# A change to a kernel

A Trainium2 kernel in raw Bass. Each change is traced through the code before it is run; then its result is given, and at the end why.

## The inputs

From the reference program:

~~~python
kernel_name = 'mk_adaln_ffn_d2_seqx_r8_a4c9dd'
~~~

The reference program's inputs, by name, type and shape:

~~~text
x: float32 [128, 32, 512]
itok_B_78_3631: int32 [128]
itok_B_3_7: int32 [128]
L0_cond_log_dt: float32 [32]
L0_cond_C: float32 [32, 64, 2]
L0_cond_log_A_real: float32 [32, 64]
L0_cond_A_imag: float32 [32, 64]
L0_cond_D: float32 [32]
L0_ffn_base_w: float32 [512, 512]
L0_ffn_base_b: float32 [512]
L0_ffn_A: float32 [64, 512]
L0_ffn_B: float32 [16, 512, 64]
L0_ffn_router_w: float32 [16, 512]
L1_cond_weight: float32 [8, 512, 512]
L1_ffn_weight: float32 [512, 512]
L1_ffn_bias: float32 [512]
L1_ffn_centroids: float32 [64, 512]
L1_ffn_assignments: int32 [512]
~~~

## The kernel

This version passes the check below. Parts that the changes do not touch are left out, as marked.

~~~python
import math
from contextlib import ExitStack
import concourse.bass as bass
from concourse import mybir
P = 128
B, H, L = 128, 32, 512
LB = L // P
NM = 64
E, R = 16, 64
AR = R + E
IDS = 8
C = 64
GH = 4
NG = H // GH
XB = 3
TB = 4
NT = B // TB + IDS - 1
TD = 6
TK = 3
NTD = 40
NS = -(-NT // TD)
# ... lines 22 to 25 left out
FA, FB = 16, 32
KPITCH = L + P
SCALING = 0.5
MAGIC = 1.5 * 2.0 ** 23
TURN = 6.283185
DOTS = 6
NWT = LB + 1
PREP = [("expert", e) for e in range(E)] + [("ffn", k) for k in range(LB)] + [("centroids", 0)]
HW = L // 2 + AR // 2
REC = R + 1
PLACES = B * H + P
NQ = 2
LISTS = E
SB = 4
SLOTS = 80
NBATCH = SLOTS // SB
DL = 8
PTS = 6
NMERGE = LB * IDS
ORDER = (4, 5, 6, 7, 0, 1, 2, 3)
MERGE_BATCH = [2, 3, 5, 6, 8, 9] + list(range(11, 17))
NM2 = len(MERGE_BATCH)
MC_FIRST = 4
# ... lines 49 to 55 left out
MERGE_TILE = [-1] * FRONT + [3 * p for p in MERGE_TRIPLE]
MERGE_TURN = [None] * NM2 + MERGE_TILE
# ... lines 58 to 66 stand in the diff
F32R = mybir.dt.float32r
I32 = mybir.dt.int32
BF16 = mybir.dt.bfloat16
U32 = mybir.dt.uint32
ALU = mybir.AluOpType
ACT = mybir.ActivationFunctionType
AX = mybir.AxisListType.X
def build(nc, x, lengths, adapter_ids, log_dt, ssm_c, log_a_real, a_imag, ssm_d, base_w, base_b,
          lora_a, lora_b, router_w, cond_w, ffn_w, ffn_bias, centroids, assignments, out):
    ctx = ExitStack()
    def sem(name):
        return ctx.enter_context(nc.semaphore(name))
    def alloc(stack, name, shape, dt=F32):
        return stack.enter_context(nc.sbuf_tensor(name, shape, dt))
# ... lines 81 to 84 left out
    rec_dram = nc.dram_tensor("gated_by_expert", (REC_ROWS, REC), F32, kind="Internal").ap()
    with ctx:
# ... lines 87 to 98 left out
        l0 = ExitStack()
# ... lines 100 to 115 left out
        rmax = alloc(l0, "r_max", [P, GH])
        rex = alloc(l0, "r_exp", [P, GH, E])
        rsum = alloc(l0, "r_sum", [P, GH])
        rinv = alloc(l0, "r_inv", [P, GH])
        rprob = alloc(l0, "r_prob", [P, GH, E])
        rtop = alloc(l0, "r_top", [P, NQ, GH])
        rmark = alloc(l0, "r_mark", [P, GH])
        rden = alloc(l0, "r_den", [P, GH])
        rw = alloc(l0, "r_weight", [P, GH, NQ])
        req = alloc(l0, "r_equal", [P, GH, E])
        roh = alloc(l0, "r_onehot", [P, GH, NQ, E], BF16)
        rcomb = alloc(l0, "r_either", [P, GH + 1, E], BF16)
# ... lines 128 to 134 stand in the diff
        ones_b = alloc(l0, "ones_b", [P, P], BF16)
        row_id = alloc(l0, "delta_row_of_head", [P, H, NQ], I32)
        s_n = alloc(l0, "slot_counts", [P, E])
        s_ni = alloc(l0, "slot_counts_i", [P, E], I32)
# ... lines 139 to 148 left out
        s_idle = alloc(l0, "idle_page_of_slot", [P, 1])
        s_page0 = alloc(l0, "slot_page_base", [P, E])
# ... lines 151 to 165 stand in the diff
        wa = [alloc(l0, f"base_a_router_{n}", [P, LB, 2, HW], F32R) for n in ("hi", "lo")]
        xg += [alloc(l0, "x_group_2", [P, GH, L])]
        mask = alloc(l0, "length_mask", [P, LB, B])
        ar = [alloc(l0, f"res_and_logits_{n}", [P, GH, AR]) for n in range(2)]
        y32 = [alloc(l0, f"y_masked_{n}", [P, LB, B]) for n in range(2)]
        d_row = alloc(l0, "skip_of_heads", [1, H * FB])[:, :]
# ... lines 172 to 178 stand in the diff
        k_split = [xg[n + 1][0:FA, :, :].rearrange("a i l -> a (i l)")[:, 0:H * FB].bitcast(F32R)
                   .rearrange("a (h b) -> a h b", h=H) for n in range(2)]
# ... lines 181 to 297 left out
        last = ORDER[-1]
# ... lines 299 to 304 left out
        gl = [xts[n][1][:, :, :].rearrange("p k b -> p (k b)") for n in range(2)]
# ... lines 306 to 308 left out
        accp = [ctx.enter_context(nc.psum_tensor(f"acc{j}", [P, 2, 512], F32)) for j in range(GH // 2)]
        acc = [accp[i // 2][:, i % 2, :] for i in range(GH)]
        wb = [bank(f"work{i}") for i in range(2)]
        bb = [bank(f"bcast{i}") for i in range(2)]
# ... lines 313 to 353 left out
        ar_ev = sem("res_and_logits_evacuated")
        r_sub = sem("logits_shifted")
        r_exp = sem("logits_exp")
        oh_rdy = sem("onehots_ready")
        g_rdy = sem("gated_records_ready")
        pf_ps = sem("places_in_psum")
        p_rdy = sem("places_ready")
        id_rdy = sem("record_rows_ready")
        rt_rdy = sem("row_numbers_ready")
        s_rec = [sem(f"records_stored_{n}") for n in range(2)]
        pr_ps = sem("prepared_in_psum")
        pr_hi = sem("prepared_hi")
# ... lines 366 to 375 stand in the diff
        e_ps = sem("expert_in_psum")
        d_ev = sem("delta_ready")
        s_add = [sem(f"delta_added_{n}") for n in range(DL)]
        b_done = sem("base_added")
        x1_rdy = sem("x1_ready")
# ... lines 381 to 388 left out
        ct_mm = sem("merged_cT_in_psum")
# ... lines 390 to 437 left out
        def turns(buf, t):
            return sum(buf(u) == buf(t) for u in range(t + 1))
        def next_user(buf, t):
            return [u for u in range(t + 1, NT) if buf(u) == buf(t)][0:1]
        def merged(m):
            return ORDER[m // LB], (m + 2 * (m >= NMERGE - LB)) % LB
# ... lines 444 to 450 stand in the diff
            return PTS - 1 if m < 4 else MERGE_BATCH[m - 4] + 5
        def merges_before(b):
            return sum(x < b for x in MERGE_BATCH)
        def mc_before(b):
            return MC_FIRST + sum(x < b for x in MC_BATCH)
        def merges_at(t):
            return [m for m in range(NM2, NMERGE) if MERGE_TURN[m] == t]
        class Chain:
# ... lines 459 to 461 left out
            def after(self, ins, other=None):
                if other is not None:
                    self.others[other.name] = self.others.get(other.name, 0) + 1
                    ins.then_inc(other, 1)
                    self.eng.wait_ge(other, self.others[other.name])
                    return
                self.n += 1
                ins.then_inc(self.s, 1)
                self.eng.wait_ge(self.s, self.base + self.n)
        def load_x(sp, n, i, g):
            sp.dma_start(xg[n][:, i, :], x[:, bass.ds(GH * g + i, 1), :].rearrange("b h l -> b (h l)")
                         ).then_inc(s_x[n], 16)
        hankel = bass.AP(k_dram.tensor, 0, [[1, P], [H * KPITCH, 2], [KPITCH, H], [1, L]])
# ... lines 475 to 483 stand in the diff
            return bass.AP(t.tensor, 0, [[NM, H], [0, 2], [1, NM]])
        @block.sync
        def _(sp):
            sp.dma_start(c_raw, ssm_c).then_inc(s_par, 16)
            sp.dma_start(modes[:, 0, :], twice(log_a_real)).then_inc(s_par, 16)
            sp.dma_start(len_i, bass.AP(lengths.tensor, 0, [[0, P], [1, B]])).then_inc(s_db, 16)
            sp.dma_start(ids_ri, bass.AP(adapter_ids.tensor, 0, [[0, P], [1, B]])).then_inc(s_db, 16)
            sp.dma_start(ids_ci, adapter_ids.rearrange("(b a) -> b a", a=1)).then_inc(s_db, 16)
            sp.dma_start(w_id[:, :, :], base_w.rearrange("(a p) l -> p a l", p=P)).then_inc(s_w0l, 16)
            sp.dma_start(ar_raw[0:R, :], lora_a).then_inc(s_w0l, 16)
            sp.dma_start(ar_raw[R:AR, :], router_w).then_inc(s_w0l, 16)
# ... lines 495 to 501 left out
            sp.dma_start(b0_bc[:, :], bass.AP(base_b.tensor, 0, [[0, P], [1, L]])).then_inc(s_db, 16)
# ... lines 503 to 523 left out
            for g in range(1, NG):
                if g >= NG - 3:
# ... lines 526 to 528 left out
                    sp.dma_start(raw[g - NG + 4], cw[g - NG + 4, :, :, :]).then_inc(s_raw[g - NG + 4], 16)
# ... lines 530 to 538 left out
            sp.dma_start(raw[0], cw[0, :, :, :]).then_inc(s_raw[0], 16)
            def load_raw(e):
# ... lines 541 to 546 stand in the diff
                if m >= 2:
                    sp.wait_ge(cw_lo, m - 1)
                sp.dma_start(w_blk[m % 2], cw[e, :, :, P * k:P * k + P]
                             ).then_inc(s_raw[m % 2], 16)
# ... lines 551 to 565 stand in the diff
                    load_raw(RAW_AFTER[b])
# ... lines 567 to 572 left out
            sp.dma_start(b1_bc[:, :], bass.AP(ffn_bias.tensor, 0, [[0, P], [1, L]])).then_inc(s_db, 16)
# ... lines 574 to 584 left out
            def load_rows(t, to, s):
                sp.dma_start(to, x1_tile[t, :, :]).then_inc(s, 16)
# ... lines 587 to 647 left out
        def _(pool):
# ... lines 649 to 664 left out
            def slot_constants():
# ... lines 666 to 668 left out
                chain.after(g.affine_select(out=tri32, in_=tri32, compare_op=ALU.is_ge, fill=0.0, base=-1,
                                            pattern=[[1, P]], channel_multiplier=-1))
# ... lines 671 to 673 left out
                chain.after(g.tensor_copy(level[:, :], level0[:, :]), rt_rdy)
                chain.after(g.memset(s_tri[:, :, :], 1.0))
                chain.after(g.affine_select(out=s_tri[:, :, :], in_=s_tri[:, :, :], compare_op=ALU.is_ge, fill=0.0,
                                            base=-1, pattern=[[1, E], [-1, E]], channel_multiplier=0), rt_rdy)
# ... lines 678 to 698 stand in the diff
                            channel_multiplier=1), s_sort)
            chain.after(g.memset(tri8, 1.0))
            chain.after(g.affine_select(out=tri8, in_=tri8, compare_op=ALU.is_ge, fill=0.0, base=-1,
                            pattern=[[1, IDS], [-1, IDS]], channel_multiplier=0), s_sort)
# ... lines 703 to 706 left out
            chain.after(g.affine_select(out=quad, in_=quad, compare_op=ALU.is_equal, fill=0.0, base=0,
                            pattern=[[1, TB], [-1, TB], [0, H]], channel_multiplier=0), s_sort)
# ... lines 709 to 716 left out
            def y_low(h):
                pool.wait_ge(y_hi, h + 1)
                g.tensor_tensor(yT[h % 2][1][:, :, :], y32[h % 2][:, :, :], yT[h % 2][0][:, :, :].bitcast(F32),
                                ALU.subtract).then_inc(y_lo, 1)
# ... lines 721 to 727 stand in the diff
                pool.wait_ge(x1_rdy, GH * gr + GH)
                if gr == 0:
                    pool.wait_ge(t_rdy, 1)
# ... lines 731 to 752 stand in the diff
                if h + 1 < H:
# ... lines 754 to 756 left out
                if gr >= 1 and i == 3:
                    store_records(gr - 1, 0, 3)
                if gr >= 2 and i < 2:
# ... lines 760 to 774 stand in the diff
                to_row = pt[b % PTS][:, j, R:REC].bitcast(U32)
                g.indirect_dma_start(d_dram, bass.IndirectOffsetOnAxis(ap=to_row, axis=0), dl[s % DL],
                                     None, bounds_check=last_d, oob_is_err=True).then_inc(s_add[s % DL], 16)
# ... lines 778 to 782 left out
            g.iota(cidx[:, :], [[0, 1]], base=0, channel_multiplier=1, **imprecise).then_inc(s_l1c, 1)
# ... lines 784 to 790 left out
            def store_out(t, src, s):
                g.indirect_dma_start(out_rows, bass.IndirectOffsetOnAxis(ap=slot_row[:, t:t + 1], axis=0),
                                     src, None, bounds_check=last_row, oob_is_err=False).then_inc(s, 16)
# ... lines 794 to 806 left out
        def _(act):
# ... lines 808 to 844 left out
            def u_high(h):
# ... lines 846 to 848 left out
                a.activation(uT[h % 2][0][:, :, :], wb[0][:, :], ACT.Copy).then_inc(u_hi, 1)
# ... lines 850 to 854 left out
            def ar_evac(h):
                gr, i = h // GH, h % GH
                act.wait_ge(b_done, h + 1)
                if gr >= 2 and i == 0:
                    act.wait_ge(g_rdy, gr - 1)
                a.activation(ar[gr % 2][:, i, :].rearrange("p (m c) -> p m c", m=2), accp[h % 2][:, :, L // 2:HW],
                             ACT.Copy).then_inc(ar_ev, 1)
            def prepare_high(t):
                kind, n = PREP[t]
                act.wait_ge(pr_ps, t + 1)
                if kind == "expert":
                    if t == 0:
                        act.wait_ge(s_kst, 96)
                    o = bw[0:R, n, :]
                elif kind == "ffn":
                    o = f_w[0][:, n, :]
# ... lines 871 to 879 stand in the diff
            for h in range(H):
# ... lines 881 to 887 left out
                if 1 <= h <= len(PREP):
# ... lines 889 to 894 stand in the diff
                    act.wait_ge(mc_ps, e - 1)
                a.activation(ctb[e % 2], centroid_bank(e), ACT.Copy).then_inc(ct_ev, 1)
            def centroids_high(e):
                act.wait_ge(mc_ps, e + 1)
                a.activation(mc[:, e, :, 0:C], bb[1][:, 0:LB * C].rearrange("p (k c) -> p k c", k=LB), ACT.Copy
                             ).then_inc(mc_hi, 1)
# ... lines 901 to 913 left out
            def gated_high(b):
                act.wait_ge(tp_ps, b + 1)
                if b >= 2:
                    act.wait_ge(e_ps, SB * (b - 1))
# ... lines 918 to 937 stand in the diff
                if b == 0:
# ... lines 939 to 952 left out
            def x_high(t):
                act.wait_ge(xd_ps, t + 1)
                a.activation(xts[t % 2][0][:, :, :], wb[t % 2][:, :], ACT.Copy).then_inc(xd_hi, 1)
            def dots_exp(st):
                act.wait_ge(dt_sh, st + 1)
# ... lines 958 to 1006 left out
        def _(dve):
# ... lines 1008 to 1061 left out
            chain.after(v.scalar_tensor_tensor(S["gr"], S["gr"], 2.0, S["rden"], ALU.mult, ALU.mult))
# ... lines 1063 to 1174 left out
            def head_out(h):
                gr, i = h // GH, h % GH
                dve.wait_ge(ar_ev, h + 1)
                v.tensor_tensor(xg[gr % XB][:, i, :].rearrange("p (m c) -> p m c", m=2), accp[h % 2][:, :, 0:L // 2],
                                xg[gr % XB][:, i, :].rearrange("p (m c) -> p m c", m=2), ALU.add).then_inc(x1_rdy, 1)
            def prepare_low(t):
# ... lines 1181 to 1184 left out
                if kind == "expert":
                    v.tensor_tensor(bw[R:P, n, :], bb[1][0:R, :], bw[0:R, n, :].bitcast(F32), ALU.subtract
                                    ).then_inc(pr_lo, 1)
                else:
                    v.tensor_tensor(f_w[1][:, n, :], bb[1][:, :], f_w[0][:, n, :].bitcast(F32), ALU.subtract
# ... lines 1190 to 1249 stand in the diff
                ch.after(v.tensor_scalar(s_ni[:, 1:2], s_ni[:, 0:1], IDLE - 1, None, ALU.bitwise_and))
                ch.after(v.tensor_scalar(s_idle[:, :], s_ni[:, 1:2], float(LISTS * PLACES // P), None, ALU.add))
# ... lines 1252 to 1256 left out
            for h in range(H):
                gr, i = h // GH, h % GH
                if h:
# ... lines 1260 to 1265 stand in the diff
                    y_mask(h + 1)
                if h == 0:
# ... lines 1268 to 1270 left out
                    sort_parts()
                if h == 2:
# ... lines 1273 to 1279 stand in the diff
                if 1 <= h <= len(PREP):
# ... lines 1281 to 1301 stand in the diff
            st.after(v.tensor_copy(s_pages[:, :], s_ni[:, :]))
            st.after(v.tensor_tensor(s_pr[:, :, :], s_tri[:, :, :], s_pages[:, :].rearrange("p (o e) -> p o e", o=1)
                                     .broadcast_to([P, E, E]), ALU.mult))
            st.after(v.reduce_sum(s_first[:, :], s_pr[:, :, :], AX))
# ... lines 1306 to 1314 left out
            v.reduce_sum(s_tab[:, :], s_w[:, :, :], AX).then_inc(tb_ev, 1)
            def centroids_low(e):
                dve.wait_ge(mc_hi, e + 1)
                v.tensor_tensor(mc[:, e, :, C:2 * C], bb[1][:, 0:LB * C].rearrange("p (k c) -> p k c", k=LB),
                                mc[:, e, :, 0:C].bitcast(F32), ALU.subtract).then_inc(mc_ev, 1)
            centroids_low(0)
            dve.wait_ge(tb_ps, 1)
            v.tensor_copy(page_row[:, :], wb[0][0:1, 0:P]).then_inc(tb_rdy, 1)
            v.tensor_copy(exp_row[:, :], wb[0][0:1, P:2 * P]).then_inc(tb_rdy, 1)
# ... lines 1324 to 1329 left out
            def delta_out(s):
# ... lines 1331 to 1334 left out
                v.tensor_tensor(dl[s % DL], acc[j], b0_bc[:, :], ALU.add).then_inc(d_ev, 1)
            def split_low(m):
                dve.wait_ge(cw_hi, m + 1)
                v.tensor_tensor(w_sp[m % 2][1][:, :, :], w_blk[m % 2], w_sp[m % 2][0][:, :, :].bitcast(F32),
                                ALU.subtract).then_inc(cw_lo, 1)
            def merged_low(m):
                dve.wait_ge(m_hi, m + 1)
                e, k = merged(m)
                if m == NMERGE - LB:
# ... lines 1344 to 1351 stand in the diff
            for b in range(NBATCH):
                if b + 1 < NBATCH:
# ... lines 1354 to 1365 left out
            def x_low(t):
                dve.wait_ge(xd_hi, t + 1)
                v.tensor_tensor(xts[t % 2][1][:, :, :], wb[t % 2][:, :].rearrange("p (k b) -> p k b", k=LB),
                                xts[t % 2][0][:, :, :].bitcast(F32), ALU.subtract).then_inc(xd_lo, 1)
# ... lines 1370 to 1490 left out
        def _(pe):
# ... lines 1492 to 1537 left out
            def y_conv(h):
# ... lines 1539 to 1549 left out
                last.then_inc(y_ps, 1)
            def prepare(t):
# ... lines 1552 to 1555 left out
                if kind == "expert":
                    pe.wait_ge(s_bl, 64)
                    for a in range(4):
                        last = nc.tensor.transpose(bb[1][0:R, P * a:P * a + P], b_raw[:, a, n, :], ident[:, :])
                elif kind == "ffn":
                    pe.wait_ge(s_fwl, 32)
                    for a in range(4):
                        last = nc.tensor.transpose(bb[1][:, P * a:P * a + P], w_id[:, a, P * n:P * n + P], ident[:, :])
                else:
                    for a in range(LB):
# ... lines 1566 to 1581 stand in the diff
                if h >= 2:
                    pe.wait_ge(x1_rdy, h - 1)
                for a, b in ((0, 0), (0, 1), (1, 0)):
                    for k in range(LB):
                        for m in range(2):
                            last = mm(accp[h % 2][:, m, 0:HW], yT[h % 2][a][:, k, :], wa[b][:, k, m, :],
                                      start=(a == b == k == 0), stop=(a == 1 and k == LB - 1))
                last.then_inc(b_done, 1)
            def sort_tables():
# ... lines 1591 to 1598 left out
                last.then_inc(t_tab, 1)
# ... lines 1600 to 1604 left out
            for h in range(H):
# ... lines 1606 to 1614 left out
                if gr and i == 2:
                    if gr == 1:
                        pe.wait_ge(t_rdy, 5)
                    places(gr - 1)
                base(h)
            def centroids(e, waits=0):
                if e < GH:
# ... lines 1622 to 1633 stand in the diff
            def centroids_back(e):
# ... lines 1635 to 1637 left out
                for k in range(LB):
                    last = mm(bb[1][:, C * k:C * k + C], ctb[e % 2][:, P * k:P * k + P], ident[0:C, 0:C],
                              start=True, stop=True)
                last.then_inc(mc_ps, 1)
            def slot_rows():
# ... lines 1643 to 1652 stand in the diff
                    centroids_back(e - 1)
                if e == 2:
                    slot_rows()
            centroids_back(MC_FIRST - 1)
            def merge_pass(m, n, waits=0):
# ... lines 1658 to 1664 left out
                for o in range(LB):
                    last = mm(merge_bank(m), w_sp[m % 2][a][:, o, :], f_w[b][:, o, :],
                              start=(n == 0 and o == 0), stop=(n == 2 and o == LB - 1))
                if n == 2:
                    last.then_inc(m_ps, 1)
# ... lines 1670 to 1672 left out
            def transpose_gated(b):
                pe.wait_ge(s_pt[b % PTS], 16 * SB * (b // PTS + 1))
                if b >= 2:
                    pe.wait_ge(gl_rdy, b - 1)
                for j in range(SB):
                    last = nc.tensor.transpose(wb[b % 2][0:R, P * j:P * j + P], pt[b % PTS][:, j, 0:R], ident[:, :])
                last.then_inc(tp_ps, 1)
            def experts_of(b):
                return [pe.value_load(exp_row[0:1, s:s + 1], min_val=0, max_val=E - 1)
                        for s in range(SB * b, SB * b + SB)]
# ... lines 1683 to 1689 stand in the diff
                        pe.wait_ge(d_ev, SB * b + j - SB + 1)
                    mm(acc[j], gh[b % 2][:, P * j:P * j + P],
                       bw[:, bass.ds(e, 1), :].rearrange("p e f -> p (e f)"), start=True, stop=False)
                    mm(acc[j], gl[b % 2][:, P * j:P * j + P],
                       bw[:, bass.ds(e, 1), :].rearrange("p e f -> p (e f)"), start=False, stop=True
                       ).then_inc(e_ps, 1)
            pe.wait_ge(tb_rdy, 2)
# ... lines 1697 to 1850 left out
~~~

## The check

Each version is built for the chip and then run in the instruction-level simulator with its race detector on. The run must end, and the outputs must be finite and agree with the reference within bounds. A version can fail by a data race, a semaphore race, a deadlock, NaN or inf, wrong values, a read of memory that it has not written, or a refusal by the build. The simulator fills memory that was never written with NaN and refuses most reads of bytes that still belong to an earlier tile.

## Change 1, to the kernel above

~~~diff
--- before.py
+++ after.py
@@ -58,9 +58,9 @@
 assert len(MERGE_TURN) == NMERGE
 IDLE = 8
 UNUSED = (96, 2000)
-FILLS = [(1, 0), (8, 1), (8, 9)]
-FILL = 17
-SPARES = FILL * P
+SPARES = E * P
+UNITS = [(GH * g, GH) for g in range(NG - 1)] + [(H - 4, 2), (H - 2, 2)]
+NU = len(UNITS)
 D_ROWS = NQ * B * H + SPARES + IDLE * P
 REC_ROWS = LISTS * PLACES + IDLE * P
 F32 = mybir.dt.float32
@@ -128,7 +128,7 @@
         rsum2 = alloc(l0, "r_places_of_experts", [P, GH, E])
         rpos = alloc(l0, "r_place_terms", [P, GH, NQ, E])
         rplace = alloc(l0, "r_places", [P, GH * NQ])
-        place_u = [alloc(l0, f"record_places_{n}", [P, GH * NQ], U32) for n in range(2)]
+        place_u = [alloc(l0, f"record_places_{n}", [P, GH * NQ], U32) for n in range(3)]
         level = alloc(l0, "places_taken", [P, E])
         level0 = alloc(l0, "places_first", [P, E])
         tri = alloc(l0, "tokens_ahead", [P, P], BF16)
@@ -151,15 +151,8 @@
         s_e = alloc(l0, "slot_expert_numbers", [P, E])
         page_row = alloc(l0, "page_of_slot", [1, P], I32)
         exp_row = alloc(l0, "expert_of_slot", [1, P], I32)
-        f_sel = alloc(l0, "list_of_fill", [P, LISTS])
-        f_pr = alloc(l0, "fill_products", [P, LISTS])
-        f_at = alloc(l0, "fill_start", [P, 1])
-        f_i = alloc(l0, "fill_start_i", [P, 2], I32)
-        f_s = alloc(l0, "fill_start_f", [P, 2])
-        f_end = alloc(l0, "fill_end", [P, 1])
-        f_add = alloc(l0, "fill_offset", [P, 1])
-        f_row = alloc(l0, "fill_start_u", [P, len(FILLS)], U32)
-        pad = alloc(l0, "fill_records", [P, FILL, REC])
+        fill_row = alloc(l0, "fill_start", [1, E], I32)
+        pad = alloc(l0, "fill_records", [P, E, REC])
         idle = pad[:, 0:IDLE, :]
         pt = [alloc(l0, f"records_of_slots_{n}", [P, SB, REC])[:, :, :] for n in range(2)]
         alloc(l0, "unused_0", [P, UNUSED[0]])
@@ -172,7 +165,7 @@
         d_at = alloc(l0, "skip_place", [1, FA])[:, :]
         d_in = alloc(l0, "skip_loaded", [1, H])[:, :]
         alloc(l0, "unused_1", [P, UNUSED[1] - H * FB - FA - H])
-        rec = [alloc(l0, f"records_{n}", [P, GH, NQ, REC]) for n in range(2)]
+        rec = [alloc(l0, f"records_{n}", [P, k, NQ, REC]) for n, k in enumerate((GH, GH, 2))]
         b_raw = alloc(l0, "lora_b", [P, 4, E, R])
         sorting = alloc(l0, "sorting", [P, 1864])
         same8 = alloc(l0, "same_adapter", [P, IDS, B])[:, :, :]
@@ -366,10 +359,12 @@
         pr_lo = sem("prepared_lo")
         tb_ev = sem("slot_table_ready")
         tb_ps = sem("slot_rows_in_psum")
-        tb_rdy = sem("slot_rows_and_zero_rows_ready")
+        tb_rdy = sem("slot_rows_ready")
         s_pt = [sem(f"records_loaded_{n}") for n in range(PTS)]
         f_rdy = sem("fill_rows_ready")
         s_fill = sem("records_filled")
+        s_page = sem("list_tails_filled")
+        z_rdy = sem("gated_zero_rows_ready")
         tp_ps = sem("gatedT_in_psum")
         gh_rdy = sem("gatedT_hi")
         gl_rdy = sem("gatedT_lo")
@@ -444,7 +439,7 @@
         def merge_bank(m):
             return bb[m % 2][:, :] if m < NM2 else acc[m % LB]
         def centroid_bank(e):
-            return wb[0][0:C, :] if e == 0 else bb[0][0:C, :]
+            return wb[0][0:C, :] if e == 0 else acc[e - 1][0:C, :] if e < MC_FIRST else bb[0][0:C, :]
         def block_turn(m):
             return m - NM2 - 6 if m < NM2 + FRONT + 4 else MERGE_TURN[m - 4] + 4
         def block_batch(m):
@@ -475,9 +470,24 @@
         def load_hankel(sp, g, i):
             src = hankel[:, :, bass.ds(GH * g + i, 1), :].rearrange("p s h l -> p s (h l)")
             sp.dma_start(sk[i][:, :, :].bitcast(F32), src).then_inc(s_sk[i], 16)
+        def unit_buffer(u):
+            return u % 2 if u < NU - 1 else 2
+        def records_stored(n, u):
+            return 16 * NQ * sum(UNITS[v][1] for v in range(n, u, 2))
+        def fill(eng, e):
+            first = eng.value_load(fill_row[0:1, e:e + 1], min_val=0, max_val=REC_ROWS - P)
+            eng.dma_start(rec_dram[bass.ds(first, P), :], pad[:, e, :]).then_inc(s_page, 16)
+        def records_ready(eng):
+            eng.wait_ge(s_fill, 16)
+            eng.wait_ge(s_page, 16 * E)
+            for n in range(2):
+                eng.wait_ge(s_rec[n], records_stored(n, NU))
         rec_pages = rec_dram.rearrange("(t p) c -> t p c", p=P)
-        def load_page(eng, s):
-            page = eng.value_load(page_row[0:1, s:s + 1], min_val=0, max_val=REC_ROWS // P - 1)
+        def page_of(eng, s):
+            return eng.value_load(page_row[0:1, s:s + 1], min_val=0, max_val=REC_ROWS // P - 1)
+        def load_page(eng, s, page=None):
+            if page is None:
+                page = page_of(eng, s)
             eng.dma_start(pt[s // SB % PTS][:, s % SB, :], rec_pages[bass.ds(page, 1), :, :]
                           .rearrange("t p c -> (t p) c")).then_inc(s_pt[s // SB % PTS], 16)
         def twice(t):
@@ -541,6 +551,9 @@
                 sp.dma_start(raw[e], cw[e, :, :, :]).then_inc(s_sk[e - GH], 16)
             sp.wait_ge(ct_mm, 1)
             load_raw(4)
+            sp.wait_ge(f_rdy, 1)
+            for e in range(0, E, 2):
+                fill(sp, e)
             sp.wait_ge(ct_mm, 2)
             def load_block(m):
                 e, k = merged(m)
@@ -551,15 +564,14 @@
             for m in range(2):
                 load_block(m)
             sp.wait_ge(tb_rdy, 2)
-            sp.wait_ge(s_fill, 16 + 16 * len(FILLS))
-            for n in range(2):
-                sp.wait_ge(s_rec[n], 16 * GH * NQ * NG // 2)
+            first_pages = [page_of(sp, s) for s in range(SB)]
+            records_ready(sp)
             for b in range(NBATCH):
                 if b >= PTS:
                     for s in range(SB * (b - PTS), SB * (b - PTS) + SB):
                         sp.wait_ge(s_add[s % DL], 16 * (s // DL + 1))
-                for j in range(SB - 1 - (b < 2)):
-                    load_page(sp, SB * b + j)
+                for j in range(SB - (b >= 2)):
+                    load_page(sp, SB * b + j, first_pages[j] if b == 0 else None)
                 if b in RAW_AFTER:
                     if b == 1:
                         sp.wait_ge(x1_st[2], 16 * len(range(2, NG, XB)))
@@ -678,21 +690,13 @@
                 chain.after(g.iota(s_e[:, :], [[1, E]], base=0, channel_multiplier=0, **imprecise), rt_rdy)
                 chain.after(g.iota(s_num[:, :], [[0, 1]], base=0, channel_multiplier=1, **imprecise), rt_rdy)
                 chain.after(g.iota(s_page0[:, :], [[PLACES // P, E]], base=0, channel_multiplier=0, **imprecise), rt_rdy)
-                chain.after(g.memset(f_sel[:, :], 1.0))
-                chain.after(g.affine_select(out=f_sel[:, :], in_=f_sel[:, :], compare_op=ALU.is_ge, fill=0.0, base=0,
-                                            pattern=[[-(P // LISTS), LISTS]], channel_multiplier=1))
-                chain.after(g.affine_select(out=f_sel[:, :], in_=f_sel[:, :], compare_op=ALU.is_ge, fill=0.0,
-                                            base=P // LISTS - 1, pattern=[[P // LISTS, LISTS]], channel_multiplier=-1),
-                            rt_rdy)
-                chain.after(g.iota(f_pr[:, :], [[-(P // LISTS), LISTS]], base=0, channel_multiplier=1, **imprecise),
-                            rt_rdy)
                 chain.after(g.memset(pad[:, :, :], 0.0))
                 pad_row = pad[:, :, R].bitcast(I32)
                 chain.after(g.iota(idle[:, :, R].bitcast(I32), [[P, IDLE]], base=NQ * B * H + SPARES, channel_multiplier=1))
                 g.dma_start(rec_dram[LISTS * PLACES:REC_ROWS, :].rearrange("(t p) c -> p t c", p=P), idle
                             ).then_inc(s_fill, 16)
                 pool.wait_ge(s_fill, 16)
-                chain.after(g.iota(pad_row, [[1, FILL]], base=NQ * B * H, channel_multiplier=FILL))
+                chain.after(g.iota(pad[:, :, R].bitcast(I32), [[P, E]], base=NQ * B * H, channel_multiplier=1), rt_rdy)
             chain.after(g.iota(iota8, [[1, IDS]], base=0, channel_multiplier=0, **imprecise), s_sort)
             chain.after(g.memset(low, 1.0))
             chain.after(g.affine_select(out=low, in_=low, compare_op=ALU.is_ge, fill=0.0, base=-1, pattern=[[-1, B]],
@@ -721,7 +725,6 @@
             last_row = pool.to_reg(B * H - 1)
             last_group = pool.to_reg(B * NG - 1)
             last_place = pool.to_reg(REC_ROWS - 1)
-            last_fill = {n: pool.to_reg(REC_ROWS // n - 1) for n in (1, 8)}
             last_d = pool.to_reg(D_ROWS - 1)
             x1_groups = x1_dram.rearrange("(b i) l -> b (i l)", i=GH)
             def store_x1(gr):
@@ -731,22 +734,24 @@
                 g.indirect_dma_start(x1_groups, bass.IndirectOffsetOnAxis(ap=sort_row[:, gr:gr + 1], axis=0),
                                      xg[gr % XB][:, :, :].rearrange("p i l -> p (i l)"), None, bounds_check=last_group,
                                      oob_is_err=False).then_inc(x1_st[gr % XB], 16)
-            def record_rows(gr):
-                if gr == 0:
+            def record_rows(u):
+                h0, n = UNITS[u]
+                to = unit_buffer(u)
+                if u == 0:
                     pool.wait_ge(rid_rdy, 1)
-                if gr >= 2:
-                    pool.wait_ge(s_rec[gr % 2], 16 * GH * NQ * (gr // 2))
-                g.tensor_copy(rec[gr % 2][:, :, :, R].bitcast(I32),
-                              row_id[:, GH * gr:GH * gr + GH, :]).then_inc(id_rdy, 1)
-            def store_records(gr, first, last):
-                pool.wait_ge(id_rdy, gr + 1)
-                pool.wait_ge(g_rdy, gr + 1)
-                pool.wait_ge(p_rdy, gr + 1)
-                both = rec[gr % 2][:, :, :, :].rearrange("p i q c -> p (i q) c")
+                if 2 <= u < NU - 1:
+                    pool.wait_ge(s_rec[u % 2], records_stored(u % 2, u))
+                g.tensor_copy(rec[to][:, 0:n, :, R].bitcast(I32), row_id[:, h0:h0 + n, :]).then_inc(id_rdy, 1)
+            def store_records(u, first, last):
+                pool.wait_ge(id_rdy, u + 1)
+                pool.wait_ge(g_rdy, u + 1)
+                pool.wait_ge(p_rdy, u + 1)
+                to = unit_buffer(u)
+                both = rec[to][:, :, :, :].rearrange("p i q c -> p (i q) c")
                 for m in range(first, last):
-                    g.indirect_dma_start(rec_dram, bass.IndirectOffsetOnAxis(ap=place_u[gr % 2][:, m:m + 1], axis=0),
+                    g.indirect_dma_start(rec_dram, bass.IndirectOffsetOnAxis(ap=place_u[to][:, m:m + 1], axis=0),
                                          both[:, m, :], None, bounds_check=last_place, oob_is_err=False
-                                         ).then_inc(s_rec[gr % 2], 16)
+                                         ).then_inc(s_rec[u % 2], 16)
             y_low(0)
             for h in range(H):
                 gr, i = h // GH, h % GH
@@ -760,15 +765,14 @@
                     store_records(gr - 2, (3, 5)[i], (5, 8)[i])
                 if i == 3:
                     record_rows(gr)
+            record_rows(NU - 1)
             store_records(NG - 2, 3, GH * NQ)
-            store_records(NG - 1, 0, GH * NQ)
-            pool.wait_ge(f_rdy, 1)
-            for m, (n, at) in enumerate(FILLS):
-                g.indirect_dma_start(rec_dram.rearrange("(t n) c -> t (n c)", n=n),
-                                     bass.IndirectOffsetOnAxis(ap=f_row[:, m:m + 1], axis=0),
-                                     pad[:, at:at + n, :].rearrange("p j c -> p (j c)"), None,
-                                     bounds_check=last_fill[n], oob_is_err=False).then_inc(s_fill, 16)
+            for u in (NU - 2, NU - 1):
+                store_records(u, 0, UNITS[u][1] * NQ)
             store_x1(NG - 1)
+            pool.wait_ge(ct_mm, 3)
+            for n in range(2):
+                g.memset(gl[n][R:P, :].bitcast(F32), 0.0).then_inc(z_rdy, 1)
             for s in range(SLOTS):
                 b, j = s // SB, s % SB
                 pool.wait_ge(d_ev, s + 1)
@@ -871,9 +875,10 @@
                 else:
                     o = f_c[:, :, :].rearrange("p k c -> p (k c)")
                 a.activation(o, bb[1][0:o.shape[0], 0:o.shape[1]], ACT.Copy).then_inc(pr_hi, 1)
-            def routing_exp(gr):
-                act.wait_ge(r_sub, gr + 1)
-                a.activation(rex[:, :, :], rex[:, :, :], ACT.Exp).then_inc(r_exp, 1)
+            def routing_exp(u):
+                n = UNITS[u][1]
+                act.wait_ge(r_sub, u + 1)
+                a.activation(rex[:, 0:n, :], rex[:, 0:n, :], ACT.Exp).then_inc(r_exp, 1)
             u_high(0)
             u_high(1)
             y_high(0)
@@ -889,6 +894,8 @@
                     prepare_high(h - 1)
                 if i == 0 and gr:
                     routing_exp(gr - 1)
+                if h == H - 2:
+                    routing_exp(NU - 2)
             def centroids_copy(e):
                 act.wait_ge(ct_mm, e + 1)
                 if e >= 2:
@@ -918,20 +925,20 @@
                 for half in (slice(0, R), slice(R, P)):
                     a.activation(gh[b % 2][half, :], wb[b % 2][0:R, :], ACT.Copy).then_inc(gh_rdy, 1)
             ar_evac(H - 1)
-            routing_exp(NG - 1)
-            for e in range(MC_FIRST - 1):
+            routing_exp(NU - 1)
+            centroids_copy(0)
+            centroids_high(0)
+            act.wait_ge(f_rdy, 1)
+            for e in range(1, MC_FIRST):
+                for n in range(1 + 6 * (e - 1), min(1 + 6 * e, E), 2):
+                    fill(act, n)
                 centroids_copy(e)
                 centroids_high(e)
-            centroids_copy(MC_FIRST - 1)
+            gated_high(0)
             act.wait_ge(tb_rdy, 2)
-            act.wait_ge(s_fill, 16 + 16 * len(FILLS))
-            for n in range(2):
-                act.wait_ge(s_rec[n], 16 * GH * NQ * NG // 2)
-            for b in range(4):
-                for j in range(SB - 1 - (b < 2), SB):
-                    load_page(act, SB * b + j)
-            centroids_high(MC_FIRST - 1)
-            gated_high(0)
+            records_ready(act)
+            for b in range(2, 4):
+                load_page(act, SB * b + SB - 1)
             for b in range(NBATCH):
                 if b + 1 < NBATCH:
                     gated_high(b + 1)
@@ -1190,60 +1197,63 @@
                                     ).then_inc(pr_lo, 1)
             ch = chain
             marks = iota_e[:, :].rearrange("p (o e) -> p o e", o=1).broadcast_to([P, GH, E])
-            def over(t, n=E):
-                return t.rearrange("p (i o) -> p i o", o=1).broadcast_to([P, GH, n])
-            def top(q):
-                ch.after(v.reduce_max(rtop[:, q, :], rprob[:, :, :], AX))
-                ch.after(v.tensor_tensor(req[:, :, :], rprob[:, :, :], over(rtop[:, q, :]), ALU.is_equal))
-                ch.after(v.tensor_tensor(req[:, :, :], req[:, :, :], marks, ALU.mult))
-                ch.after(v.reduce_max(rmark[:, :], req[:, :, :], AX))
-                ch.after(v.tensor_tensor(req[:, :, :], marks, over(rmark[:, :]), ALU.is_equal))
-            def routing(gr, piece):
+            def over(t, n):
+                return t.rearrange("p (i o) -> p i o", o=1).broadcast_to([P, n, E])
+            def top(q, n):
+                prob, equal = rprob[:, 0:n, :], req[:, 0:n, :]
+                ch.after(v.reduce_max(rtop[:, q, 0:n], prob, AX))
+                ch.after(v.tensor_tensor(equal, prob, over(rtop[:, q, 0:n], n), ALU.is_equal))
+                ch.after(v.tensor_tensor(equal, equal, marks[:, 0:n, :], ALU.mult))
+                ch.after(v.reduce_max(rmark[:, 0:n], equal, AX))
+                ch.after(v.tensor_tensor(equal, marks[:, 0:n, :], over(rmark[:, 0:n], n), ALU.is_equal))
+            def routing(u, piece):
+                h0, n = UNITS[u]
+                to, gr, i0 = unit_buffer(u), h0 // GH, h0 % GH
+                prob, equal = rprob[:, 0:n, :], req[:, 0:n, :]
                 if piece == 0:
-                    dve.wait_ge(ar_ev, GH * gr + GH)
-                    lg = ar[gr % 2][:, :, R:AR]
-                    ch.after(v.reduce_max(rmax[:, :], lg, AX))
-                    v.tensor_tensor(rex[:, :, :], lg, over(rmax[:, :]), ALU.subtract).then_inc(r_sub, 1)
+                    dve.wait_ge(ar_ev, h0 + n)
+                    lg = ar[gr % 2][:, i0:i0 + n, R:AR]
+                    ch.after(v.reduce_max(rmax[:, 0:n], lg, AX))
+                    v.tensor_tensor(rex[:, 0:n, :], lg, over(rmax[:, 0:n], n), ALU.subtract).then_inc(r_sub, 1)
                 elif piece == 1:
-                    dve.wait_ge(r_exp, gr + 1)
-                    ch.after(v.reduce_sum(rsum[:, :], rex[:, :, :], AX))
-                    ch.after(v.reciprocal(rinv[:, :], rsum[:, :]))
-                    ch.after(v.tensor_tensor(rprob[:, :, :], rex[:, :, :], over(rinv[:, :]), ALU.mult))
-                    top(0)
-                    ch.after(v.tensor_copy(roh[:, :, 0, :], req[:, :, :]))
-                    ch.after(v.scalar_tensor_tensor(rprob[:, :, :], req[:, :, :], -2.0, rprob[:, :, :],
-                                                    ALU.mult, ALU.add))
+                    dve.wait_ge(r_exp, u + 1)
+                    ch.after(v.reduce_sum(rsum[:, 0:n], rex[:, 0:n, :], AX))
+                    ch.after(v.reciprocal(rinv[:, 0:n], rsum[:, 0:n]))
+                    ch.after(v.tensor_tensor(prob, rex[:, 0:n, :], over(rinv[:, 0:n], n), ALU.mult))
+                    top(0, n)
+                    ch.after(v.tensor_copy(roh[:, 0:n, 0, :], equal))
+                    ch.after(v.scalar_tensor_tensor(prob, equal, -2.0, prob, ALU.mult, ALU.add))
                 elif piece == 2:
-                    top(1)
-                    ch.after(v.tensor_copy(roh[:, :, 1, :], req[:, :, :]))
-                    v.tensor_tensor(rcomb[:, 0:GH, :], roh[:, :, 0, :], roh[:, :, 1, :], ALU.add).then_inc(oh_rdy, 1)
-                    ch.after(v.scalar_tensor_tensor(rden[:, :], rtop[:, 0, :], 1e-6, rtop[:, 1, :], ALU.add, ALU.add))
-                    ch.after(v.reciprocal(rinv[:, :], rden[:, :]))
+                    top(1, n)
+                    ch.after(v.tensor_copy(roh[:, 0:n, 1, :], equal))
+                    v.tensor_tensor(rcomb[:, 0:n, :], roh[:, 0:n, 0, :], roh[:, 0:n, 1, :], ALU.add
+                                    ).then_inc(oh_rdy, 1)
+                    ch.after(v.scalar_tensor_tensor(rden[:, 0:n], rtop[:, 0, 0:n], 1e-6, rtop[:, 1, 0:n],
+                                                    ALU.add, ALU.add))
+                    ch.after(v.reciprocal(rinv[:, 0:n], rden[:, 0:n]))
                     for q in range(NQ):
-                        ch.after(v.scalar_tensor_tensor(rw[:, :, q], rtop[:, q, :], SCALING, rinv[:, :],
+                        ch.after(v.scalar_tensor_tensor(rw[:, 0:n, q], rtop[:, q, 0:n], SCALING, rinv[:, 0:n],
                                                         ALU.mult, ALU.mult))
-                    if gr >= 2:
-                        dve.wait_ge(s_rec[gr % 2], 16 * GH * NQ * (gr // 2))
-                    v.tensor_tensor(rec[gr % 2][:, :, :, 0:R],
-                                    ar[gr % 2][:, :, 0:R].rearrange("p i (o r) -> p i o r", o=1)
-                                    .broadcast_to([P, GH, NQ, R]),
-                                    rw[:, :, :].rearrange("p i (q o) -> p i q o", o=1).broadcast_to([P, GH, NQ, R]),
+                    if 2 <= u < NU - 1:
+                        dve.wait_ge(s_rec[u % 2], records_stored(u % 2, u))
+                    v.tensor_tensor(rec[to][:, 0:n, :, 0:R],
+                                    ar[gr % 2][:, i0:i0 + n, 0:R].rearrange("p i (o r) -> p i o r", o=1)
+                                    .broadcast_to([P, n, NQ, R]),
+                                    rw[:, 0:n, :].rearrange("p i (q o) -> p i q o", o=1).broadcast_to([P, n, NQ, R]),
                                     ALU.mult).then_inc(g_rdy, 1)
                 else:
-                    dve.wait_ge(pf_ps, gr + 1)
+                    dve.wait_ge(pf_ps, u + 1)
                     ahead = bb[0][:, 0:(GH + 1) * E].rearrange("p (i e) -> p i e", i=GH + 1)
-                    taken = level[:, :].rearrange("p (o e) -> p o e", o=1).broadcast_to([P, GH, E])
-                    ch.after(v.tensor_tensor(rsum2[:, :, :], ahead[:, 0:GH, :], taken, ALU.add))
+                    taken = level[:, :].rearrange("p (o e) -> p o e", o=1).broadcast_to([P, n, E])
+                    ch.after(v.tensor_tensor(rsum2[:, 0:n, :], ahead[:, 0:n, :], taken, ALU.add))
                     ch.after(v.tensor_tensor(level[:, :], level[:, :], ahead[:, GH, :], ALU.add))
-                    ch.after(v.tensor_tensor(rpos[:, :, :, :], rsum2[:, :, :].rearrange("p i (o e) -> p i o e", o=1)
-                                             .broadcast_to([P, GH, NQ, E]), roh[:, :, :, :], ALU.mult))
-                    if gr >= 2:
-                        dve.wait_ge(s_rec[gr % 2], 16 * GH * NQ * (gr // 2))
-                    ch.after(v.reduce_sum(rplace[:, :], rpos[:, :, :, :].rearrange("p i q e -> p (i q) e"), AX))
-                    v.tensor_copy(place_u[gr % 2][:, :], rplace[:, :]).then_inc(p_rdy, 1)
+                    ch.after(v.tensor_tensor(rpos[:, 0:n, :, :], rsum2[:, 0:n, :].rearrange("p i (o e) -> p i o e", o=1)
+                                             .broadcast_to([P, n, NQ, E]), roh[:, 0:n, :, :], ALU.mult))
+                    if 2 <= u < NU - 1:
+                        dve.wait_ge(s_rec[u % 2], records_stored(u % 2, u))
+                    ch.after(v.reduce_sum(rplace[:, 0:NQ * n], rpos[:, 0:n, :, :].rearrange("p i q e -> p (i q) e"), AX))
+                    v.tensor_copy(place_u[to][:, 0:NQ * n], rplace[:, 0:NQ * n]).then_inc(p_rdy, 1)
             def slot_offsets():
-                ch.after(v.tensor_tensor(rpos[:, 0, 0, :], f_sel[:, :], f_pr[:, :], ALU.mult))
-                ch.after(v.reduce_sum(f_add[:, :], rpos[:, 0, 0, :], AX))
                 ch.after(v.tensor_scalar(b0_bc[:, :], b0_bc[:, :], 0.5, None, ALU.mult))
                 ch.after(v.memset(s_w[:, 1, E:E + 1], 0.0))
                 ch.after(v.tensor_copy(s_ni[:, 0:1], s_num[:, 0:1]))
@@ -1260,6 +1270,8 @@
                     head_out(h - 1)
                 if gr and i == 0:
                     routing(gr - 1, 0)
+                if h == H - 2:
+                    routing(NU - 2, 0)
                 if h + 2 < H:
                     u_low(h + 2)
                 if h + 1 < H:
@@ -1273,7 +1285,7 @@
                     sort_places()
                     sort_slots()
                 if h == 3:
-                    dve.wait_ge(rt_rdy, 7)
+                    dve.wait_ge(rt_rdy, 6)
                     slot_offsets()
                 if h == 4:
                     sort_tables()
@@ -1281,21 +1293,17 @@
                     prepare_low(h - 1)
                 if gr and i < 3:
                     routing(gr - 1, i + 1)
+                if h == H - 2:
+                    routing(NU - 2, 1)
+                if h == H - 1:
+                    routing(NU - 2, 2)
             head_out(H - 1)
-            for piece in range(4):
-                routing(NG - 1, piece)
+            routing(NU - 1, 0)
+            routing(NU - 2, 3)
+            for piece in range(1, 4):
+                routing(NU - 1, piece)
             st = ch
-            st.after(v.tensor_tensor(f_pr[:, :], f_sel[:, :], level[:, :], ALU.mult))
-            st.after(v.reduce_sum(f_at[:, :], f_pr[:, :], AX))
-            st.after(v.tensor_scalar(f_i[:, 0:1], f_at[:, :], 7.0, None, ALU.add))
-            st.after(v.tensor_scalar(f_i[:, 1:2], f_i[:, 0:1], 3, None, ALU.arith_shift_right))
-            st.after(v.tensor_copy(f_s[:, 1:2], f_i[:, 1:2]))
-            st.after(v.tensor_scalar(f_end[:, :], f_s[:, 1:2], 8.0, None, ALU.mult))
-            st.after(v.tensor_tensor(f_s[:, 0:1], f_at[:, :], f_add[:, :], ALU.add))
-            st.after(v.tensor_tensor(f_end[:, :], f_s[:, 0:1], f_end[:, :], ALU.is_ge))
-            st.after(v.scalar_tensor_tensor(f_row[:, 0:1], f_end[:, :], 2.0 ** 20, f_s[:, 0:1], ALU.mult, ALU.add))
-            st.after(v.tensor_tensor(f_row[:, 1:2], f_s[:, 1:2], f_add[:, :], ALU.add))
-            v.scalar_tensor_tensor(f_row[:, 2:3], f_s[:, 1:2], 8.0, f_add[:, :], ALU.add, ALU.add).then_inc(f_rdy, 1)
+            v.tensor_copy(fill_row[:, :], level[0:1, :]).then_inc(f_rdy, 1)
             st.after(v.tensor_tensor(s_n[:, :], level[:, :], level0[:, :], ALU.subtract))
             st.after(v.tensor_scalar(s_ni[:, :], s_n[:, :], float(P - 1), None, ALU.add))
             st.after(v.tensor_scalar(s_ni[:, :], s_ni[:, :], 7, None, ALU.arith_shift_right))
@@ -1344,8 +1352,6 @@
                     dve.wait_ge(x1_sum, SHRINK)
                 v.tensor_tensor(mw[1][:, e, k, :], merge_bank(m), mw[0][:, e, k, :].bitcast(F32), ALU.subtract
                                 ).then_inc(m_lo, 1)
-            for n in range(2):
-                v.memset(gl[n][R:P, :].bitcast(F32), 0.0).then_inc(tb_rdy, 1)
             gated_low(0)
             for n in range(XB):
                 dve.wait_ge(x1_st[n], 16 * len(range(n, NG, XB)))
@@ -1566,16 +1572,17 @@
                         last = nc.tensor.transpose(bb[1][:, C * a:C * a + C], cent_raw[:, P * a:P * a + P],
                                                    ident[0:C, 0:C])
                 last.then_inc(pr_ps, 1)
-            def places(gr):
-                pe.wait_ge(oh_rdy, gr + 1)
-                if gr:
-                    pe.wait_ge(p_rdy, gr)
+            def places(u):
+                n = UNITS[u][1]
+                pe.wait_ge(oh_rdy, u + 1)
+                if u:
+                    pe.wait_ge(p_rdy, u)
                 mm(bb[0][:, 0:(GH + 1) * E], tri[:, :], rcomb[:, :, :].rearrange("p i e -> p (i e)"), start=True,
                    stop=False)
-                for i in range(GH):
-                    n = GH - i
-                    last = mm(bb[0][:, E * (i + 1):(GH + 1) * E].rearrange("p (o e) -> p o e", o=n), ones_b[:, :],
-                              rcomb[:, i:i + 1, :].broadcast_to([P, n, E]), start=False, stop=(i == GH - 1))
+                for i in range(n):
+                    k = GH - i
+                    last = mm(bb[0][:, E * (i + 1):(GH + 1) * E].rearrange("p (o e) -> p o e", o=k), ones_b[:, :],
+                              rcomb[:, i:i + 1, :].broadcast_to([P, k, E]), start=False, stop=(i == n - 1))
                 last.then_inc(pf_ps, 1)
             def base(h):
                 pe.wait_ge(y_lo, h + 1)
@@ -1622,12 +1629,16 @@
                     pe.wait_ge(s_raw[e], 16)
                 else:
                     pe.wait_ge(s_sk[e - GH], 16 * NG + 16)
-                if e:
+                if e >= MC_FIRST:
                     pe.wait_ge(ct_ev, e)
-                else:
+                if e == 0:
                     pe.wait_ge(pr_hi, len(PREP))
                 if waits:
                     pe.wait_ge(m_lo, waits)
+                if 0 < e < MC_FIRST:
+                    pe.wait_ge(x1_rdy, H - 1 if e < 3 else H)
+                if e == MC_FIRST:
+                    pe.wait_ge(p_rdy, NU)
                 for o in range(LB):
                     last = mm(centroid_bank(e), f_c[:, o, :], raw[e][:, o, :], start=(o == 0), stop=(o == LB - 1))
                 last.then_inc(ct_mm, 1)
@@ -1643,10 +1654,10 @@
                 pe.wait_ge(tb_ev, 1)
                 mm(wb[0][0:1, 0:P], s_tab[:, 0:1], ident[:, :], start=True, stop=True)
                 mm(wb[0][0:1, P:2 * P], s_tab[:, 1:2], ident[:, :], start=True, stop=True).then_inc(tb_ps, 1)
+            places(NU - 2)
             centroids(0)
-            places(NG - 1)
             centroids_back(0)
-            pe.wait_ge(p_rdy, NG)
+            places(NU - 1)
             for e in range(1, MC_FIRST):
                 centroids(e)
                 if e > 1:
@@ -1683,7 +1694,7 @@
             def experts(b, numbers):
                 pe.wait_ge(gl_rdy, b + 1)
                 if b == 0:
-                    pe.wait_ge(tb_rdy, 4)
+                    pe.wait_ge(z_rdy, 2)
                     pe.wait_ge(x1_rdy, H)
                 for j, e in enumerate(numbers):
                     if b:
~~~

### Trace

1. Hunks in order.
- Constants: `FILLS`/`FILL` go; `SPARES = E*P` = 2048; `UNITS` has 9 entries (seven of 4 heads, then (28,2), (30,2)), so NU = 9.
- Allocations: third `place_u`; `f_*` tensors replaced by `fill_row`; `pad` 17 to 16 records; third `rec` for 2 heads.
- Semaphores: `s_page` and `z_rdy` are new.
- `centroid_bank`: e = 1..3 moves from `bb[0]` to `acc[0..2]`.
- Helpers `records_stored`, `fill`, `records_ready`, `page_of`.
- SP: even fills, four pages each for batches 0 and 1.
- Pool: constants, `record_rows`/`store_records` per unit, `gl` memset moved here.
- ACT: `routing_exp` per unit, odd fills, `gated_high(0)` ahead of two page loads.
- DVE: routing per unit, new tail order, `fill_row` copy, memset removed.
- PE: `places` per unit, changed centroid waits, `z_rdy`.

2. Store counts. `s_rec[0]` serves units 0,2,4,6,8: 4·8+4 = 36 DMAs, 576; `records_stored(0,9)` = 32·18 = 576. `s_rec[1]` serves 1,3,5,7: 28 DMAs, 448 = 32·14. Reuse waits: unit 2 asks 128 (all of unit 0); unit 7 asks 384 (units 1,3,5). Unit 5's stores are issued by Pool at h = 27, 28, 29, ahead of `record_rows(7)` at h = 31. Could unit 8's increments meet a wait meant for unit 6's buffer? Unit 6's wait for 384 is passed before `p_rdy` 7, and unit 8 stores need `p_rdy` 9. Only full totals are awaited later.

3. Unit 8 uses `rec[2]`, `place_u[2]` without a reuse wait. They have no earlier user. With n = 2, columns m = 0..3 address `[P,2,NQ,REC]` exactly. `id_rdy` follows Pool order 0..7, then 8, matching `wait_ge(id_rdy, u + 1)`.

4. DVE order at h = 30: head_out(29), routing(7,0), routing(6,3), routing(7,1). `routing(7,0)` needs `ar_ev` 30, already awaited by head_out(29), and overwrites `rex`, last read in routing(6,1) at h = 28. Does routing(7,1) spoil `roh` before unit 6 uses it? The `rpos` product of (6,3) is closed by `ch.after` first. `rcomb` is rewritten in (7,2), after `pf_ps` 7 was awaited. ACT makes `r_exp` 8 at `h == H - 2`, from `r_sub` 8, which DVE issued earlier in the same trip.

5. Tail: PE runs places(7) (`oh_rdy` 8 from h = 31, `p_rdy` 7), centroids(0), centroids_back(0), places(8). DVE runs head_out(31), routing(8,0), routing(7,3), routing(8,1..3). ACT runs ar_evac(31), routing_exp(8) on `r_sub` 9, then centroids_copy(0). PE's places(8) needs `p_rdy` 8 from routing(7,3), which needs places(7). Every edge points backwards, so there is no cycle here.

6. `places` with n = 2: the first matmul covers all five blocks; i = 0 adds to blocks 1..4, i = 1 to 2..4. Block 4 is therefore the total of the two valid heads, plus the extra `rcomb` slot as before. Blocks 2 and 3 carry stale heads, but DVE reads `ahead[:, 0:n, :]` and block GH only.

7. Banks. centroids(1), (2) write `acc[0]`, `acc[1]`, i.e. `accp[0]`, last used by head 30. `x1_rdy` 31 means head_out(30) finished, which itself waited `ar_ev` 31. centroids(3) writes `accp[1]` after `x1_rdy` 32. No two engines meet in one bank. Should losing `ct_ev` for e = 1..3 matter? Each has its own bank. The first experts write to `acc[0]` comes after the copies, assuming the hidden head of centroids_back awaits `ct_ev`; its matmul reads `ctb`, so it must. `bb[0]` is last read for unit 8; centroids(4) waits `p_rdy` 9, and any earlier merge follows `tb_ev` in `slot_rows`, which DVE signals later still.

8. Fills. SP gives e = 0,2,..,14 (8). ACT gives 1,3,5; 7,9,11; 13,15 (8). 16·16 = 256 matches `s_page`. `fill_row` is a fp32 to int32 copy of `level[0:1]`; partition 0 holds the all-token totals because `ones_b` sums them. A list has 4224 rows and at most 4096 records, so 128 rows from its level stay inside it and cover the rest of its last page. Stores and fills touch disjoint rows. Spare rows `NQ*B*H + P*e + p` are distinct and below `SPARES`.

9. Constant readiness. Remaining `rt_rdy` increments: `level`, `s_tri`, `s_e`, `s_num`, `s_page0`, `pad` = 6, as DVE now waits. `pad`'s second iota follows `pool.wait_ge(s_fill, 16)`, so the idle DMA has read it. The fills read `pad` after `f_rdy`, behind DVE's `rt_rdy` 6.

10. Does `gated_high(0)` ahead of ACT's page loads hang? It needs `tp_ps` 1, hence `s_pt[0]` at 64. SP now loads all four pages of batch 0. Its `records_ready` needs ACT's fills, which precede `gated_high(0)`. The two ACT loads then fill batches 2 and 3, where SP gives three. Batches 0..3 come to 64 each.

11. SP waits `f_rdy` before `ct_mm` 2 and before the blocks. `f_rdy` depends on places(8) and ACT's first copy, and raw 1..3 were loaded earlier, so it arrives without anything later on SP.

12. `gl` zero rows: Pool writes `gl[n][R:P]` after `ct_mm` 3, and PE waits `z_rdy` 2 before experts(0). DVE's gated_low writes other partitions. Which earlier tensor lies under `xts[n][1]` is in lines left out. `ct_mm` 3 covers PE reads through centroids(2); Pool has also passed `p_rdy` 9 and `g_rdy` 9. DVE slot-table reads or a centroid source later than `raw[2]` would not be covered, but nothing printed puts `gl` there. fp32 memset in SBUF is legal on Pool.

13. Space. Before `pt`, roughly 510 B go; `rec[2]` adds 1040 B, a net growth near 540 B. The total and the later overlays are not printed, so no sum can be formed.

14. Weighing: counts, banks, unit hand-offs and the new tail order close. The riskiest new access is Pool's `gl` memset, closed towards PE by `pe.wait_ge(z_rdy, 2)` and towards the old contents by `pool.wait_ge(ct_mm, 3)`, as far as the layout can be judged. If anything breaks, a race on those bytes is the likeliest; the forecast is a pass.

Verdict before the run: it passes the check (chance of passing: 73 in 100).

### Result

The version passed the check.

## Why change 1 passed

A near version failed with a semaphore race:

~~~text
SemaphoreRace: SP (I-307) waits for semaphore $161 slot_rows_and_zero_rows_ready >= 2, which can be met by Pool (I-2665) (incremented it to 1), Pool (I-2666) (incremented it to 2) and also by DVE (I-5470) (incremented it to 3), DVE (I-5471) (incremented it to 4): on hardware the wait may pass after either.
~~~

From that version to this one (the hunks that bear on the fault; 4 others are left out):

~~~diff
--- before.py
+++ after.py
@@ -359,9 +360,10 @@
         tb_ev = sem("slot_table_ready")
         tb_ps = sem("slot_rows_in_psum")
-        tb_rdy = sem("slot_rows_and_zero_rows_ready")
+        tb_rdy = sem("slot_rows_ready")
         s_pt = [sem(f"records_loaded_{n}") for n in range(PTS)]
         f_rdy = sem("fill_rows_ready")
         s_fill = sem("records_filled")
         s_page = sem("list_tails_filled")
+        z_rdy = sem("gated_zero_rows_ready")
         tp_ps = sem("gatedT_in_psum")
         gh_rdy = sem("gatedT_hi")
@@ -770,5 +773,5 @@
             pool.wait_ge(ct_mm, 3)
             for n in range(2):
-                g.memset(gl[n][R:P, :].bitcast(F32), 0.0).then_inc(tb_rdy, 1)
+                g.memset(gl[n][R:P, :].bitcast(F32), 0.0).then_inc(z_rdy, 1)
             for s in range(SLOTS):
                 b, j = s // SB, s % SB
@@ -1692,5 +1695,5 @@
                 pe.wait_ge(gl_rdy, b + 1)
                 if b == 0:
-                    pe.wait_ge(tb_rdy, 4)
+                    pe.wait_ge(z_rdy, 2)
                     pe.wait_ge(x1_rdy, H)
                 for j, e in enumerate(numbers):
~~~

The easiest place to break was the count that says the slot rows are readable. SP executes `sp.wait_ge(tb_rdy, 2)` and then loads page numbers from `page_row`; only DVE's `v.tensor_copy(page_row[:, :], ...)` and `v.tensor_copy(exp_row[:, :], ...)` should satisfy it.

In the kernel before the change, `tb_rdy` also counted the two `gl` memsets. All four increments were DVE's, with the memsets later in its stream, so a count of 2 meant both rows.

The change moves the memsets to Pool behind `pool.wait_ge(ct_mm, 3)`. PE issues `slot_rows()` only after centroids(2), which makes `ct_mm` 3, so nothing orders Pool's increments after DVE's copies or after SP's wait.

The near version kept `tb_rdy` on those memsets. Its message shows exactly that: Pool I-2665 and I-2666 bring the count to 2, DVE I-5470 and I-5471 to 4, and SP I-307 could pass on Pool's pair with the rows unwritten.

Here the memsets do `.then_inc(z_rdy, 1)` and PE asks `pe.wait_ge(z_rdy, 2)` before its first expert. The deciding rule, as the message shows it, is that only one set of increments may be able to meet a wait: an increment that could meet it in place of those it counts must be ordered after that wait or after the increments it counts.

On a chip. No chip run of this version is shown, and a pass in the simulator leaves that open.

The trace in hindsight. Step 12 came nearest: it paired Pool's memsets with `z_rdy` 2. It never counted `tb_rdy`, whose two DVE increments and waits for 2 are the point the near version broke, so the real risk was only partly closed. Step 8 words one bound loosely: the offset `P*e + p`, not the row number with `NQ*B*H` added, lies below `SPARES`. Recounted: 576 and 448 for `s_rec`, 256 for `s_page`, 6 for `rt_rdy`, 64 for each of batches 0 to 3. Step 7 assumed the hidden head of `centroids_back`, step 12 rested on the unseen body of gated_low and the unseen layout under `gl`, and step 13 had no total. The pass settles, for the simulator, the doubts about old contents under `gl`, the reuse of the `acc` banks and the space.

To carry over. When work that increments a shared semaphore moves to another engine, recount every wait on that semaphore and check that its threshold can be reached only by the increments it is meant to stand for.
